# A change to a kernel

A Trainium2 kernel in raw Bass for eight cores. Each change is traced through the code before it is run; then its result is given, and at the end why.

## The inputs

From the reference program:

~~~python
kernel_name = 'mk_sandwich_d1_jaxref_2048_1a94cc'
~~~

The reference program's inputs, by name, type and shape, before any split over the cores:

~~~text
L0_attn_x: float32 [4, 4096, 2048]
L0_attn_wq: float32 [2048, 2048]
L0_attn_wk: float32 [512, 2048]
L0_attn_wv: float32 [512, 2048]
L0_attn_wo: float32 [2048, 2048]
L0_ffn_gate_w: float32 [8, 2048]
L0_ffn_gate_b: float32 [8]
L0_ffn_W1: float32 [8, 1024, 2048]
L0_ffn_W2: float32 [8, 2048, 1024]
L0_ffn_W3: float32 [8, 1024, 2048]
L0_ffn_Ws1: float32 [1024, 2048]
L0_ffn_Ws2: float32 [2048, 1024]
L0_ffn_Ws3: float32 [1024, 2048]
~~~

## The kernel

This version passes the check below. Parts that the changes do not touch are left out, as marked.

~~~python
import numpy as np
import ml_dtypes
from contextlib import ExitStack
import concourse.bass as bass
import concourse.mybir as mybir
from concourse.bass_utils import run_bass_kernel_spmd
F32 = mybir.dt.float32
BF16 = mybir.dt.bfloat16
I32 = mybir.dt.int32
AF = mybir.ActivationFunctionType
ALU = mybir.AluOpType
AX = mybir.AxisListType
B, S, D = 4, 4096, 2048
H, HKV, DH = 16, 4, 128
NKVG = H // HKV
CHUNK = 128
GRP = 512
TPG = GRP // 128
EPS = 1e-5
NEXP = 8
I_IN = 1024
SIZES = (768, 768, 768, 768, 512, 512, 384, 256, 256, 256, 128, 128, 128)
ORDER = (4, 10, 0, 7, 1, 11, 2, 8, 3, 12, 5, 9, 6)
NSLOT = len(SIZES)
# ... lines 25 to 33 stand in the diff
P13 = [j for j in PIECES if j < 8]
P2 = [j for j in PIECES if j >= 8]
NVS = 6
NEG_BIG = 1.0e30
NPRE, NMAIN = 4, 4
NG = NPRE + NMAIN
TP, TM = NPRE * GRP, NMAIN * GRP
NTILE = TM // 128
# ... lines 42 to 50 left out
def decay_tables():
    f32 = np.float32
    i = np.arange(1, H + 1, dtype=f32)
    lam = np.exp2((f32(-8.0) * i / f32(H)).astype(f32))
    r = np.arange(CHUNK, dtype=f32)
    dd = np.zeros((CHUNK, H * CHUNK), f32)
    qd = np.zeros((CHUNK, H * CHUNK), f32)
    kd = np.zeros((CHUNK, H), f32)
    kp = np.zeros((CHUNK, NPRE * TPG * H), f32)
    bb = np.zeros(H, f32)
    for h in range(H):
# ... lines 62 to 66 left out
        for c in range(NPRE * TPG):
            kp[:, c * H + h] = np.exp((-lam[h] * (f32(TP) - f32(1.0) - f32(c * CHUNK) - r)).astype(f32))
# ... lines 69 to 72 left out
    at, cols = {}, []
    def put(name, a):
        at[name] = sum(c.shape[1] for c in cols)
# ... lines 76 to 85 left out
SLOTS = [(sum(SIZES[:i]), SIZES[i], i) for i in ORDER]
# ... lines 87 to 93 left out
HALVES = {12: (1, 1, 2, 2, 2, 2, 1, 1), 10: (1, 1, 1, 2, 1, 2, 1, 1), 8: (1,) * 8,
          6: (1, 1, 1, 0, 1, 1, 1, 0), 4: (0, 1, 0, 1, 0, 1, 0, 1), 2: (0, 0, 0, 1, 0, 0, 0, 1)}
def block_number(kind, ga, i):
    first = ga * 8 if ga < NPRE else NPRE * 8 + (ga - NPRE) * 24
    return first + {"k": 0, "v": 4, "q": 8}[kind] + i
# ... lines 99 to 109 left out
        self.sem = sem
# ... lines 111 to 113 left out
    def up(self, *key, by=1):
        self.n += by
        self.value[key] = self.n
        return by
    def at(self, *key):
        return self.known[key] if self.known else 1
def build_program(known):
    nc = bass.Bass("TRN2", target_bir_lowering=False)
    signals = {}
    def din(name, shape, dtype=F32):
        return nc.dram_tensor(name, list(shape), dtype, kind="ExternalInput")
    x_in = din("x", (TM, D))
    xpre_in = din("xpre", (TP, D))
    wq_in = din("wq", (H * 128, D))
    wk_in = din("wk", (128, 16 * 512))
    wv_in = din("wv", (128, 16 * 512))
    wo_in = din("wo", (4, 128, H * 512))
# ... lines 131 to 141 left out
    cosm = din("cosm", (NMAIN, 128, GRP))
    sinm = din("sinm", (NMAIN, 128, GRP))
    ddiag_in = din("ddiag", (CHUNK, H * CHUNK))
    qdec_in = din("qdec", (CHUNK, H * CHUNK))
    kdm_in = din("kdm", (CHUNK, H))
    kdp_in = din("kdp", (CHUNK, NPRE * TPG * H))
    ident_in = din("ident", (128, 128), BF16)
    out_d = nc.dram_tensor("out", [TM, D], F32, kind="ExternalOutput")
    scr_x2 = nc.dram_tensor("scr_x2", [TM, D], F32, kind="Internal")
    scr_xn2 = nc.dram_tensor("scr_xn2", [TM, D], BF16, kind="Internal")
# ... lines 152 to 154 left out
    scr_y = nc.dram_tensor("scr_y", [ROWS, D], F32, kind="Internal")
    scr_o = nc.dram_tensor("scr_o", [NTILE, 128, H * 128], BF16, kind="Internal")
    scr_wq = nc.dram_tensor("scr_wq", [H * 128, D], BF16, kind="Internal")
    with ExitStack() as OUT:
        e = OUT.enter_context
        def signal(name):
            s = Signal(e(nc.semaphore(name)), known.get(name, {}))
            signals[name] = s
            return s
# ... lines 164 to 167 left out
        d_sin = [signal(f"d_sin{i}") for i in range(2)]
        d_x = [signal(f"d_x{i}") for i in range(3)]
        d_wqcv = [signal(f"d_wqcv{i}") for i in range(8)]
        d_wq = [signal(f"d_wq{i}") for i in range(NWQ)]
# ... lines 172 to 178 stand in the diff
        d_zero = signal("d_zero")
# ... lines 180 to 186 stand in the diff
        d_out = [signal(f"d_out{i}") for i in range(4)]
        pe_tp = signal("pe_tp")
        pe_d = signal("pe_d")
        pe_st = signal("pe_st"); pe_u = signal("pe_u")
        pe_s = signal("pe_s"); pe_o = signal("pe_o")
        pe_op = signal("pe_op"); pe_lg = signal("pe_lg")
        pe_hs = signal("pe_hs"); pe_rk = signal("pe_rk")
# ... lines 194 to 203 left out
        a_ag = signal("a_ag"); a_r = signal("a_r")
        a_hs = signal("a_hs"); a_h = signal("a_h"); a_y = signal("a_y"); a_out = signal("a_out")
        g_rope = signal("g_rope"); g_qt = signal("g_qt")
        g_vs = signal("g_vs"); g_x2 = signal("g_x2")
# ... lines 208 to 210 left out
        ident_s = e(nc.sbuf_tensor("ident_s", [128, 128], BF16))
# ... lines 212 to 216 left out
        zero_i = e(nc.sbuf_tensor("zero_i", [128, NCOL], I32))
# ... lines 218 to 220 left out
        def tensors(stack, t, specs, tag):
            for name, n, cols, dt in specs:
                made = [stack.enter_context(nc.sbuf_tensor(f"{tag}_{name}{i}", [128, cols], dt))
                        for i in range(n)]
                t[name] = made if n > 1 else made[0]
        A, Bt, C = {}, {}, {}
        with ExitStack() as PA:
            tensors(PA, A, (
                ("kfm", 1, HKV * GRP, BF16), ("v", 1, TPG * 512, BF16), ("ktok", 1, TPG * 512, BF16),
                ("vs", NVS, 512, BF16)), "a")
            with ExitStack() as first:
                tensors(first, A, (("q", 2, 4 * GRP, BF16), ("qt", 2, 4 * GRP, BF16)), "a")
            with ExitStack() as second:
                tensors(second, A, (("vsp", 4, 2048, BF16),), "a")
            tensors(PA, A, (
# ... lines 236 to 240 left out
                ("ddiag", 1, H * 128, BF16), ("qdec", 1, H * 128, BF16),
                ("kdm", 1, H, F32), ("kdp", 1, NPRE * TPG * H, F32),
                ("xn1T1", 1, 16 * GRP, BF16), ("wq", NWQ, D, BF16), ("wk", 1, 16 * 512, BF16),
                ("xn1T0", 1, 16 * GRP, BF16), ("x", 3, D, F32), ("xn1", 2, D, BF16),
                ("wv", 1, 16 * 512, BF16)), "a")
# ... lines 246 to 264 stand in the diff
                    ("q1", 128, F32), ("q2", 128, F32), ("q3", 128, F32),
                    ("small", 64, F32), ("rem", (NSLOT + 1) * 8, F32), ("dl", NSLOT * 8, F32),
                    ("ex", NSLOT, F32),
                    ("addr", 2 * NTILE, I32), ("row", 2 * NTILE, I32), ("tk", NCOL, I32),
                    ("i13", NSLOT * 8, I32), ("i2", NSLOT * 4, I32),
                    ("j13", NSLOT * len(P13), I32), ("j2", NSLOT * len(P2), I32)):
# ... lines 271 to 280 stand in the diff
        def _(sy):
            def load_x(n):
                src, row = (xpre_in, n * 128) if n < 16 else (x_in, (n - 16) * 128)
                if n >= 3:
                    sy.wait_ge(a_ln.sem, a_ln.at("a", n - 3))
                sy.dma_start(out=A["x"][n % 3][:], in_=src.ap()[row:row + 128, :]).then_inc(
                    d_x[n % 3].sem, d_x[n % 3].up(n, by=16))
            def load_rope(ga):
                c_in, s_in, g = (cosp, sinp, ga) if ga < NPRE else (cosm, sinm, ga - NPRE)
                if ga >= 2:
                    last = ("k", ga - 2, 3) if ga - 2 < NPRE else ("q", ga - 2, H - 1)
                    sy.wait_ge(v_d.sem, v_d.at(block_number(*last)))
                sy.dma_start(out=A["cos"][ga % 2][:], in_=c_in.ap()[g]).then_inc(
                    d_cos[ga % 2].sem, d_cos[ga % 2].up(ga, by=16))
                sy.dma_start(out=A["sin"][ga % 2][:], in_=s_in.ap()[g]).then_inc(
                    d_sin[ga % 2].sem, d_sin[ga % 2].up(ga, by=16))
            def load_wq(ga, h):
                if ga == NPRE:
                    sy.wait_ge(d_wqcv[h // 2].sem, d_wqcv[h // 2].at(h // 2))
                if h >= NWQ:
                    sy.wait_ge(pe_d.sem, pe_d.at(block_number("q", ga, h - NWQ)))
                elif ga > NPRE:
                    sy.wait_ge(pe_d.sem, pe_d.at(block_number("q", ga - 1, h + H - NWQ)))
                sy.dma_start(out=A["wq"][h % NWQ][:], in_=scr_wq.ap()[h * 128:(h + 1) * 128, :]).then_inc(
                    d_wq[h % NWQ].sem, d_wq[h % NWQ].up(ga, h, by=16))
            def store_o(ga, bk):
                g = ga - NPRE
                sy.wait_ge(a_o.sem, a_o.at(unit_number(ga, bk, TPG - 1)))
                sy.dma_start(out=scr_o.ap()[g * TPG:(g + 1) * TPG].rearrange("c p n -> p c n")[
                    :, :, bk * 512:(bk + 1) * 512],
                    in_=A["o"][bk % 2][:].rearrange("p (c n) -> p c n", c=TPG)).then_inc(
                        d_ost[bk % 2].sem, d_ost[bk % 2].up(ga, bk, by=16))
            def load_og(t):
                if t < 3:
                    sy.wait_ge(pe_d.sem, pe_d.at(block_number("k", NG - 1, 3)))
                    for i in range(2):
                        sy.wait_ge(d_ost[i].sem, d_ost[i].at(NPRE, 2 + i))
                else:
                    sy.wait_ge(pe_op.sem, pe_op.at(t - 3, 3))
# ... lines 320 to 322 left out
                sy.dma_start(out=Bt["og"][t % 3][:], in_=scr_o.ap()[t]).then_inc(
                    d_og[t % 3].sem, d_og[t % 3].up(t, by=16))
            def load_xb(t):
                if t == 0:
# ... lines 327 to 336 stand in the diff
            load_rope(0)
            sy.dma_start(out=A["kdp"][:], in_=kdp_in.ap()).then_inc(d_kdp.sem, d_kdp.up("t", by=16))
            for n in range(3, 8):
                load_x(n)
            load_rope(1)
            sy.dma_start(out=A["kdm"][:], in_=kdm_in.ap()).then_inc(d_kdm.sem, d_kdm.up("t", by=16))
            sy.dma_start(out=gb_s[:], in_=gb_in.ap()).then_inc(d_gb.sem, d_gb.up("gb", by=16))
            sy.dma_start(out=rtab[:], in_=rtab_in.ap()).then_inc(d_rtab.sem, d_rtab.up("t", by=16))
            sy.dma_start(out=tokid[:], in_=tokid_in.ap()).then_inc(d_tokid.sem, d_tokid.up("t", by=16))
            sy.dma_start(out=tri[:], in_=tri_in.ap()).then_inc(d_tri.sem, d_tri.up("t", by=16))
            sy.wait_ge(v_init.sem, v_init.at("zero"))
            sy.dma_start(out=scr_tok.ap().rearrange("(p c) o -> p (c o)", p=128), in_=zero_i[:]).then_inc(
                d_zero.sem, d_zero.up("t", by=16))
            for ga in range(NPRE):
                for n in range(4 * ga + 8, min(4 * ga + 12, NX + 3)):
                    load_x(n)
                load_rope(ga + 2)
            for h in range(NWQ):
                load_wq(NPRE, h)
            for ga in range(NPRE, NG):
                more = ga + 1 < NG
                if ga + 1 < NG and ga + 1 > NPRE + 1:
                    load_rope(ga + 1)
                x_at = {0: (4 * ga + 7, 4 * ga + 8), 5: (4 * ga + 9,), 9: (4 * ga + 10,)}
                for s in range(H):
                    for n in x_at.get(s, ()):
                        if n < 4 * NG:
                            load_x(n)
                    if s + NWQ < H:
                        load_wq(ga, s + NWQ)
                    elif more:
                        load_wq(ga + 1, s + NWQ - H)
                    if s == 0 and ga > NPRE:
                        store_o(ga - 1, 3)
                    if s % 4 == 0 and s > 4:
                        store_o(ga, s // 4 - 2)
# ... lines 373 to 386 stand in the diff
                sy.dma_start(out=scr_xn2.ap()[t * 128:(t + 1) * 128, :], in_=Bt["xn2"][t % 2][:]).then_inc(
                    d_xn2st[t % 2].sem, d_xn2st[t % 2].up(t, by=16))
            sy.wait_ge(d_scat.sem, d_scat.at(NTILE - 1, 1))
            sy.dma_start(out=C["tk"][:], in_=scr_tok.ap().rearrange("(p c) o -> p (c o)", p=128)).then_inc(
                d_tk.sem, d_tk.up("t", by=16))
            def load_x2(t):
                if t >= 4:
                    sy.wait_ge(d_out[t % 4].sem, d_out[t % 4].at(t - 4))
                sy.dma_start(out=C["x2b"][t % 4][:], in_=scr_x2.ap()[t * 128:(t + 1) * 128, :]).then_inc(
                    d_x2b[t % 4].sem, d_x2b[t % 4].up(t, by=16))
            for s, dq, tt in Y_ORDER:
                n = y_number(s, dq, tt)
                if (s, dq, tt) == (NSLOT - 1, 0, 0):
# ... lines 400 to 405 stand in the diff
                    sy.wait_ge(a_y.sem, a_y.at(n))
                else:
                    sy.wait_ge(v_y.sem, v_y.at(n))
                row = SLOTS[s][0] + tt * 128
                sy.dma_start(out=scr_y.ap()[row:row + 128, dq * 512:(dq + 1) * 512],
                             in_=C["y"][n % NY][:]).then_inc(
                    d_yst[n % NY].sem, d_yst[n % NY].up(n, by=16))
            for n in range(len(Y_ORDER) - NY, len(Y_ORDER)):
                sy.wait_ge(d_yst[n % NY].sem, d_yst[n % NY].at(n))
            load_x2(2)
            for t in range(NTILE):
# ... lines 417 to 419 left out
                sy.dma_start(out=out_d.ap()[t * 128:(t + 1) * 128, :], in_=C["x2b"][t % 4][:]).then_inc(
                    d_out[t % 4].sem, d_out[t % 4].up(t, by=16))
# ... lines 422 to 424 left out
        def _(g_):
            def table(dst, src, sig):
                g_.dma_start(out=dst, in_=src).then_inc(sig.sem, sig.up("t", by=16))
# ... lines 428 to 431 left out
            def convert_wq(i):
                g_.dma_start(out=scr_wq.ap()[i * 256:(i + 1) * 256, :],
                             in_=wq_in.ap()[i * 256:(i + 1) * 256, :]).then_inc(
                    d_wqcv[i].sem, d_wqcv[i].up(i, by=16))
            conv = [0]
            def convert(n):
                for _ in range(n):
# ... lines 439 to 448 left out
                    g_.dma_start(out=dst.rearrange("r (h c) -> (r h) c", h=2),
                                 in_=src.rearrange("r (h c) -> (r h) c", h=2)).then_inc(
                        d_cv[j].sem, d_cv[j].up(e_, by=16))
            def rope_add(kind, ga, i, dst):
                r = rope_number(kind, ga, i)
                g_.wait_ge(v_d.sem, v_d.at(block_number(kind, ga, i)))
                g_.tensor_tensor(dst, A["rt1"][r % 2][:], A["rt2"][r % 2][:], ALU.add).then_inc(
                    g_rope.sem, g_rope.up(r))
            def scaled_main(n):
# ... lines 458 to 462 left out
                g_.wait_ge(v_d.sem, v_d.at(block_number("v", ga, c)))
# ... lines 464 to 469 left out
            for ga in range(NG):
                pre = ga < NPRE
                for kv in range(HKV):
                    if ga:
                        g_.wait_ge(pe_tp.sem, pe_tp.at("k", ga - 1, 1))
# ... lines 475 to 477 left out
                if pre:
                    for c in range(TPG):
# ... lines 480 to 483 left out
                        g_.wait_ge(v_d.sem, v_d.at(block_number("v", ga, c)))
                        dec = A["kdp"][:, (ga * TPG + c) * H:(ga * TPG + c + 1) * H]
# ... lines 486 to 502 left out
                for s in range(H):
# ... lines 504 to 506 left out
                    if i == 0:
# ... lines 508 to 510 left out
                        elif u == 0:
# ... lines 512 to 518 left out
                        A["qdec"][:, s * 128:(s + 1) * 128].rearrange(
                            "p (r i) -> p r i", r=1).broadcast_to([128, TPG, 128]), ALU.mult).then_inc(
                        g_qt.sem, g_qt.up(ga, s))
                    if s < 12:
                        scaled_main(unit_number(ga, bk + 1, i))
# ... lines 524 to 547 stand in the diff
            for i in range(2):
                g_.wait_ge(d_xn2st[i].sem, d_xn2st[i].at(NTILE - 2 + i))
            g_.wait_ge(v_r.sem, v_r.at("addr"))
            g_.wait_ge(d_zero.sem, d_zero.at("t"))
            g_.wait_ge(d_tokid.sem, d_tokid.at("t"))
            for t in range(NTILE):
                for k in range(2):
                    g_.indirect_dma_start(
                        out=scr_tok.ap(),
                        out_offset=bass.IndirectOffsetOnAxis(
                            ap=C["addr"][:, k * NTILE + t:k * NTILE + t + 1], axis=0),
                        in_=tokid[:, t:t + 1], in_offset=None).then_inc(
# ... lines 560 to 572 stand in the diff
                else:
                    s, j = (q - NRING - 8) // 12, (q - NRING - 8) % 12
                    if j < 8:
                        g_.wait_ge(pe_h.sem, pe_h.at(s, j, NBLK[s] - 1, 3))
                    else:
                        g_.wait_ge(pe_y.sem, pe_y.at(y_number(s, j - 8, SLOTS[s][1] // 128 - 1)))
            g_.wait_ge(d_tk.sem, d_tk.at("t"))
            for i in range(min(4, SLOTS[0][1] // 128)):
                gather_x(0, i)
# ... lines 582 to 591 stand in the diff
                        g_.wait_ge(d_cv[j].sem, d_cv[j].at(NEXP - 1))
                    if j in PIECES:
                        name, part, src = ("j13", P13, wb13) if j < 8 else ("j2", P2, wb2)
                        n, c0 = len(part), part.index(j)
# ... lines 596 to 598 left out
                    g_.indirect_dma_start(
                        out=C["ring"][q % NRING][:], out_offset=None, in_=src.ap(),
                        in_offset=bass.IndirectOffsetOnAxis(ap=ix, axis=0)).then_inc(
                        d_ring[q % NRING].sem, d_ring[q % NRING].up("r", s, j, by=16))
            for dq in range(4):
                q = 8 + 12 * NSLOT + dq
                ring_free(q)
                g_.dma_start(out=C["ring"][q % NRING][:],
                             in_=ws2f.ap()[dq * 128:(dq + 1) * 128, :]).then_inc(
                    d_ring[q % NRING].sem, d_ring[q % NRING].up("s2", dq, by=16))
            def gather_y(t):
                for k in range(2):
                    g_.indirect_dma_start(
                        out=C["yg"][k][t % NYG][:], out_offset=None, in_=scr_y.ap(),
                        in_offset=bass.IndirectOffsetOnAxis(
                            ap=C["row"][:, k * NTILE + t:k * NTILE + t + 1], axis=0)).then_inc(
                        d_yg[k][t % NYG].sem, d_yg[k][t % NYG].up(t, by=16))
            for n in range(len(Y_ORDER) - NY, len(Y_ORDER)):
                g_.wait_ge(d_yst[n % NY].sem, d_yst[n % NY].at(n))
            g_.wait_ge(pe_h.sem, pe_h.at(NSLOT - 1, 7, NBLK[NSLOT - 1] - 1, 3))
            for t in range(NYG):
                gather_y(t)
            for t in range(NTILE):
                g_.wait_ge(a_out.sem, a_out.at(t))
                g_.wait_ge(d_x2b[t % 4].sem, d_x2b[t % 4].at(t))
                g_.tensor_tensor(C["x2b"][t % 4][:], C["x2b"][t % 4][:], C["yg"][0][t % NYG][:],
                                 ALU.add).then_inc(g_out.sem, g_out.up(t))
# ... lines 626 to 629 left out
        def _(t_):
# ... lines 631 to 635 left out
            def transpose_x(n, half):
# ... lines 637 to 639 left out
                for kk in range(8):
                    k = half * 8 + kk
                    inst = t_.transpose(psT[:, kk * 128:(kk + 1) * 128],
                                        A["xn1"][n % 2][:, k * 128:(k + 1) * 128], ident_s[:])
                inst.then_inc(pe_tp.sem, pe_tp.up("a", n, half))
# ... lines 645 to 648 left out
            def project_k(ga, kv, ks):
# ... lines 650 to 657 left out
                if ks[-1] == 15:
                    inst.then_inc(pe_d.sem, pe_d.up(n))
            def project_v(ga, tt, ks):
# ... lines 661 to 668 left out
                if ks[-1] == 15:
                    inst.then_inc(pe_d.sem, pe_d.up(n))
            def project_q(ga, h):
# ... lines 672 to 678 left out
                inst.then_inc(pe_d.sem, pe_d.up(n))
# ... lines 680 to 710 left out
            def outputs(ga, bk, c):
# ... lines 712 to 715 left out
                t_.wait_ge(v_d.sem, v_d.at(block_number("v", ga, c)))
# ... lines 717 to 727 left out
            def transpose_k(ga, cp):
# ... lines 729 to 737 left out
                inst.then_inc(pe_tp.sem, pe_tp.up("k", ga, cp))
# ... lines 739 to 792 left out
            def transpose_b(t, half):
# ... lines 794 to 800 left out
                inst.then_inc(pe_tp.sem, pe_tp.up("b", t, half))
                tp_reader.append((v_tp, ("b", t, half)))
            def gate(t):
                t_.wait_ge(v_tp.sem, v_tp.at("b", t, 1))
                if t == 0:
                    t_.wait_ge(d_gw.sem, d_gw.at("t"))
                    t_.wait_ge(v_m.sem, v_m.at(unit_number(NG - 1, 3, 3)))
# ... lines 808 to 813 left out
            t_.wait_ge(v_d.sem, v_d.at(block_number("q", NG - 1, H - 1)))
            for t in range(NTILE):
                for dq in range(4):
                    n = t * 4 + dq
                    if n >= 6:
                        t_.wait_ge(a_ag.sem, a_ag.at((n - 6) // 4, (n - 6) % 4))
# ... lines 820 to 831 left out
                    inst.then_inc(pe_op.sem, pe_op.up(t, dq))
# ... lines 833 to 836 left out
            def shared(ic, tg, which):
                n = ic * NMAIN + tg
                bank = (4, 0, 2)[n % 3] + which
                if n >= 3:
                    p = ((n - 3) // NMAIN, (n - 3) % NMAIN)
                    if which == 0:
# ... lines 843 to 845 left out
                elif n:
                    t_.wait_ge(a_ag.sem, a_ag.at(NTILE - 1, 3))
                for k in range(16):
                    inst = t_.matmul(
                        ps[bank][:, :],
                        C["ring"][ic][:, which * 2048 + k * 128:which * 2048 + (k + 1) * 128],
                        C["xnh"][:, k * TM + tg * 512:k * TM + (tg + 1) * 512],
                        start=(k == 0), stop=(k == 15))
                inst.then_inc(pe_hs.sem, pe_hs.up(ic, tg, 1 + 2 * which))
            t_.wait_ge(a_ag.sem, a_ag.at(NTILE - 2, 3))
            for ic in range(8):
                t_.wait_ge(d_ring[ic].sem, d_ring[ic].at("s13", ic))
                for tg in range(NMAIN):
# ... lines 859 to 886 left out
                                         start=(j == 0), stop=(j == NTILE - 1))
                    inst.then_inc(pe_rk.sem, pe_rk.up("count"))
            nhalf = [0]
            def transpose_half():
# ... lines 891 to 897 stand in the diff
                    t_.wait_ge(v_tp.sem, v_tp.at("b", NTILE - 1, 1))
# ... lines 899 to 905 stand in the diff
            for s, (base, rows, place) in enumerate(SLOTS):
                nxt = SLOTS[s + 1][1] // 64 if s + 1 < NSLOT else 0
                w = rows // NBLK[s]
                t_.wait_ge(v_tp.sem, v_tp.at("x", tiles_before(s + 1) - 1, 1))
                for ic in range(8):
                    q = 8 + 12 * s + ic
                    t_.wait_ge(d_ring[q % NRING].sem, d_ring[q % NRING].at("r", s, ic))
                    for nb in range(NBLK[s]):
                        u = h_number(s, ic, nb)
                        pp = (u % 2) * 2
                        for which in range(2):
                            if u < 2:
                                t_.wait_ge(v_hs.sem, v_hs.at(7, NMAIN - 1))
                            elif which == 0:
# ... lines 920 to 922 left out
                            for k in range(16):
                                inst = t_.matmul(
                                    ps[pp + which][:, 0:w],
                                    C["ring"][q % NRING][
                                        :, which * 2048 + k * 128:which * 2048 + (k + 1) * 128],
# ... lines 928 to 936 stand in the diff
                    if dq == 0:
                        t_.wait_ge(v_h.sem, v_h.at(h_number(s, 7, NBLK[s] - 1)))
                    for tt in range(rows // 128):
                        n = y_number(s, dq, tt)
                        if n == 0:
                            t_.wait_ge(v_r.sem, v_r.at("addr"))
                        elif n >= 3 and (n - 3) % 2 == 0:
                            t_.wait_ge(a_y.sem, a_y.at(n - 3))
                        elif n >= 3:
                            t_.wait_ge(v_y.sem, v_y.at(n - 3))
                        for ic in range(8):
                            inst = t_.matmul(
                                ps[4 + n % 3][:, :],
                                C["hT"][:, ic * rows + tt * 128:ic * rows + (tt + 1) * 128],
                                C["ring"][q % NRING][:, ic * 512:(ic + 1) * 512],
# ... lines 952 to 958 left out
            for t in range(NTILE):
                for dq in range(4):
                    q = 8 + 12 * NSLOT + dq
                    n = t * 4 + dq
                    if t == 0:
                        t_.wait_ge(d_ring[q % NRING].sem, d_ring[q % NRING].at("s2", dq))
                    if n >= 7:
                        t_.wait_ge(v_out.sem, v_out.at("z", (n - 7) // 4, (n - 7) % 4))
                    for ic in range(8):
                        inst = t_.matmul(ps[n % 7][:, :],
                                         C["hs"][:, ic * TM + t * 128:ic * TM + (t + 1) * 128],
                                         C["ring"][q % NRING][:, ic * 512:(ic + 1) * 512],
# ... lines 971 to 973 left out
        def _(v):
# ... lines 975 to 993 left out
            def rope(kind, ga, i):
# ... lines 995 to 1000 left out
                v.wait_ge(pe_d.sem, pe_d.at(n))
# ... lines 1002 to 1027 left out
            def transposed_x(n, half):
                dv = A["xn1T"][n // TPG % 2][:].rearrange("p (k t) -> p k t", k=16)
                if n % TPG == 0 and half == 0 and n >= 2 * TPG:
                    v.wait_ge(pe_d.sem, pe_d.at(block_number("v", n // TPG - 2, 3)))
                v.wait_ge(pe_tp.sem, pe_tp.at("a", n, half))
# ... lines 1033 to 1042 left out
            for ga in range(NG):
# ... lines 1044 to 1052 left out
                for tt in range(TPG):
# ... lines 1054 to 1056 left out
                    v.wait_ge(pe_d.sem, pe_d.at(n))
# ... lines 1058 to 1085 left out
            def transposed_b(t, half):
                dv = Bt["xn2T"][:].rearrange("p (k t) -> p k t", k=16)
                if t == 0 and half == 0:
                    v.wait_ge(d_ost[0].sem, d_ost[0].at(NG - 1, 2))
                    v.wait_ge(d_ost[1].sem, d_ost[1].at(NG - 1, 3))
                    v.wait_ge(pe_o.sem, pe_o.at(unit_number(NG - 1, 3, 3)))
                v.wait_ge(pe_tp.sem, pe_tp.at("b", t, half))
# ... lines 1093 to 1095 left out
            def stats_b(t):
                v.wait_ge(g_x2.sem, g_x2.at(t))
                stats("b", t, Bt["ag"][t % 3], (2 * t + 1) % 8)
            for t in range(NTILE):
                slot = 2 * t % 8
                for dq in range(4):
                    v.wait_ge(pe_op.sem, pe_op.at(t, dq))
# ... lines 1103 to 1108 left out
                inst.then_inc(v_st.sem, v_st.up("bn", "ag", t))
# ... lines 1110 to 1133 left out
            def shared_h(count):
                for _ in range(count):
# ... lines 1136 to 1139 left out
                    v.wait_ge(pe_hs.sem, pe_hs.at(ic, tg, 3))
# ... lines 1141 to 1234 left out
            def transposed_half(s):
# ... lines 1236 to 1238 left out
                if i == 0 and half == 0:
                    if s >= 2:
                        v.wait_ge(pe_h.sem, pe_h.at(s - 2, 7, NBLK[s - 2] - 1, 3))
                    else:
                        v.wait_ge(pe_hs.sem, pe_hs.at(7, NMAIN - 1, 3))
                v.wait_ge(pe_tp.sem, pe_tp.at("x", n, half))
# ... lines 1245 to 1250 left out
            for s, (base, rows, place) in enumerate(SLOTS):
                nxt = SLOTS[s + 1][1] // 64 if s + 1 < NSLOT else 0
                w = rows // NBLK[s]
                for ic in range(8):
                    if ic == 0 and s:
                        v.wait_ge(pe_y.sem, pe_y.at(y_number(s, 0, 0) - 1))
                    for nb in range(NBLK[s]):
                        u = h_number(s, ic, nb)
                        v.wait_ge(a_h.sem, a_h.at(u))
                        v.wait_ge(pe_h.sem, pe_h.at(s, ic, nb, 3))
                        c0 = ic * rows + nb * w
                        v.tensor_tensor(C["hT"][:, c0:c0 + w], C["silu"][u % 2][:, 0:w],
                                        ps[(u % 2) * 2 + 1][:, 0:w], ALU.mult).then_inc(
                            v_h.sem, v_h.up(u))
# ... lines 1265 to 1267 left out
                for dq in range(4):
                    for tt in range(rows // 128):
# ... lines 1270 to 1273 left out
                        if n >= NY:
                            v.wait_ge(d_yst[n % NY].sem, d_yst[n % NY].at(n - NY))
                        v.tensor_copy(C["y"][n % NY][:], ps[4 + n % 3][:, :]).then_inc(
                            v_y.sem, v_y.up(n))
            for t in range(NTILE):
# ... lines 1279 to 1281 left out
                for dq in range(4):
# ... lines 1283 to 1285 left out
                    v.scalar_tensor_tensor(y1[:, cs], y1[:, cs], wtok[:, t:t + 1], ps[n % 7][:, :],
                                           ALU.mult, ALU.add).then_inc(
                        v_out.sem, v_out.up("z", t, dq))
                v.wait_ge(v_out.sem, v_out.n)
                v.scalar_tensor_tensor(y1[:], y2[:], wtok[:, NTILE + t:NTILE + t + 1], y1[:],
                                       ALU.mult, ALU.add).then_inc(v_out.sem, v_out.up("s", t))
# ... lines 1292 to 1296 left out
        def _(a):
# ... lines 1298 to 1314 left out
            def apply_x(n):
                if n >= 2:
                    a.wait_ge(pe_tp.sem, pe_tp.at("a", n - 2, 1))
# ... lines 1318 to 1320 left out
            def transposed_x(n, half):
                dv = A["xn1T"][n // TPG % 2][:].rearrange("p (k t) -> p k t", k=16)
                if n % TPG == 0 and half == 0 and n >= 2 * TPG:
                    ga = n // TPG - 2
                    last = ("v", ga, 3) if ga < NPRE else ("q", ga, H - 1)
                    a.wait_ge(pe_d.sem, pe_d.at(block_number(*last)))
                a.wait_ge(pe_tp.sem, pe_tp.at("a", n, half))
# ... lines 1328 to 1354 left out
            def transposed_k(ga):
                for cp in range(TPG // 2):
                    a.wait_ge(pe_tp.sem, pe_tp.at("k", ga, cp))
# ... lines 1358 to 1406 left out
            def apply_b(t):
                if t >= 2:
                    a.wait_ge(pe_tp.sem, pe_tp.at("b", t - 2, 1))
                    a.wait_ge(d_xn2st[t % 2].sem, d_xn2st[t % 2].at(t - 2))
                scales("b", t, (2 * t + 1) % 8)
                apply(Bt["xn2"][t % 2][:], Bt["ag"][t % 3][:], (2 * t + 1) % 8).then_inc(
                    a_ln.sem, a_ln.up("b", t))
            for t in range(NTILE):
# ... lines 1415 to 1418 left out
                for dq in range(4):
# ... lines 1420 to 1422 left out
                    apply(Bt["ag"][t % 3][:, cs], ps[(t * 4 + dq) % 6][:, :], 2 * t % 8).then_inc(
                        a_ag.sem, a_ag.up(t, dq))
# ... lines 1425 to 1427 left out
            for ic in range(8):
                for tg in range(NMAIN):
                    n = ic * NMAIN + tg
                    a.wait_ge(pe_hs.sem, pe_hs.at(ic, tg, 1))
                    if n >= 2:
                        a.wait_ge(v_hs.sem, v_hs.at((n - 2) // NMAIN, (n - 2) % NMAIN))
                    a.activation(C["silu"][n % 2][:], ps[(4, 0, 2)[n % 3]][:, :], AF.Silu).then_inc(
                        a_hs.sem, a_hs.up(ic, tg))
            for s, (base, rows, place) in enumerate(SLOTS):
                w = rows // NBLK[s]
                for ic in range(8):
                    for nb in range(NBLK[s]):
                        u = h_number(s, ic, nb)
                        a.wait_ge(pe_h.sem, pe_h.at(s, ic, nb, 1))
                        if u >= 2:
                            a.wait_ge(v_h.sem, v_h.at(u - 2))
                        else:
                            a.wait_ge(v_hs.sem, v_hs.at(7, NMAIN - 2 + u))
                        a.activation(C["silu"][u % 2][:, 0:w], ps[(u % 2) * 2][:, 0:w], AF.Silu).then_inc(
                            a_h.sem, a_h.up(u))
                for dq in range(4):
                    for tt in range(rows // 128):
# ... lines 1450 to 1453 left out
                        if n >= NY:
                            a.wait_ge(d_yst[n % NY].sem, d_yst[n % NY].at(n - NY))
                        a.activation(C["y"][n % NY][:], ps[4 + n % 3][:, :], AF.Copy).then_inc(
# ... lines 1457 to 1462 left out
def _stage_inputs(L0_attn_x, wq, wk, wv, wo, gate_w, gate_b, W1, W2, W3, Ws1, Ws2, Ws3):
    dd, qd, kd, kp, _ = decay_tables()
# ... lines 1465 to 1506 left out
def kernel(L0_attn_x, L0_attn_wq, L0_attn_wk, L0_attn_wv, L0_attn_wo,
# ... lines 1508 to 1516 left out
    _, counted = build_program({})
    nc, _ = build_program(counted)
# ... lines 1519 to 1524 left out
~~~

## The check

Each version is built for the chip and then run in the instruction-level simulator with its race detector on. The run must end, and the outputs must be finite and agree with the reference within bounds. A version can fail by a data race, a semaphore race, a deadlock, NaN or inf, wrong values, a read of memory that it has not written, or a refusal by the build. The simulator fills memory that was never written with NaN and refuses most reads of bytes that still belong to an earlier tile.

## Change 1, to the kernel above

~~~diff
--- before.py
+++ after.py
@@ -25,9 +25,10 @@
 ROWS = sum(SIZES)
 NCOL = ROWS // 128
 ROWS0 = max(SIZES[i] for i in ORDER[0::2])
-ROWS1 = 512
+ROWS1 = max(SIZES[i] for i in ORDER[1::2])
 NY = 12
 NYG = 4
+NXG = 6
 NRING = 8
 NWQ = 4
 PIECES = (0, 3, 6, 9)
@@ -172,7 +173,7 @@
         d_ost = [signal(f"d_ost{i}") for i in range(2)]
         d_wo = [signal(f"d_wo{i}") for i in range(4)]
         d_og = [signal(f"d_og{i}") for i in range(3)]
-        d_xb = [signal(f"d_xb{i}") for i in range(3)]
+        d_xb = [signal(f"d_xb{i}") for i in range(2)]
         d_x2st = [signal(f"d_x2st{i}") for i in range(3)]
         d_xn2st = [signal(f"d_xn2st{i}") for i in range(2)]
         d_rtab = signal("d_rtab"); d_tokid = signal("d_tokid"); d_tri = signal("d_tri")
@@ -180,7 +181,7 @@
         d_cv = {j: signal(f"d_cv{j}") for j in PIECES}
         d_ring = [signal(f"d_ring{i}") for i in range(NRING)]
         d_scat = signal("d_scat"); d_tk = signal("d_tk")
-        d_xg = [signal(f"d_xg{i}") for i in range(4)]
+        d_xg = [signal(f"d_xg{i}") for i in range(NXG)]
         d_yst = [signal(f"d_yst{i}") for i in range(NY)]
         d_yg = [[signal(f"d_yg{k}{i}") for i in range(NYG)] for k in range(2)]
         d_x2b = [signal(f"d_x2b{i}") for i in range(4)]
@@ -246,19 +247,20 @@
         A["xn1T"] = [A["xn1T0"], A["xn1T1"]]
         with ExitStack() as PB:
             tensors(PB, Bt, (
-                ("xn2T", 1, 16 * TM, BF16), ("xn2", 2, D, BF16), ("ag", 3, D, F32), ("x", 3, D, F32),
-                ("og", 3, H * 128, BF16), ("pad", 1, 1568, BF16), ("wo", 4, H * 512, BF16)), "b")
+                ("xn2T", 1, 16 * TM, BF16), ("xn2", 2, D, BF16), ("ag", 3, D, F32), ("x", 2, D, F32),
+                ("pad", 1, 3680, BF16), ("og", 3, H * 128, BF16), ("wo", 4, H * 512, BF16),
+                ("ring0", 1, 4096, BF16)), "b")
         with ExitStack() as PC:
             with ExitStack() as second:
                 tensors(second, C, (("xgT0", 1, 16 * ROWS0, BF16), ("xgT1", 1, 16 * ROWS1, BF16),
-                                    ("y", NY, 512, F32)), "c")
+                                    ("xgB", 2, D, BF16), ("y", NY, 512, F32)), "c")
             with ExitStack() as third:
                 tensors(third, C, (("yg0", 3, D, F32), ("x2b0", 2, D, F32), ("yg1", 1, D, F32),
                                    ("x2b1", 2, D, F32)), "c")
             tensors(PC, C, (("under_x", 1, 16 * TM, BF16), ("hs", 1, 8 * TM, BF16)), "c")
             with ExitStack() as fourth:
                 tensors(fourth, C, (("big", 1, NSLOT * 128, F32),), "c")
-            tensors(PC, C, (("hT", 1, 8 * ROWS0, BF16), ("xg", 4, D, BF16), ("silu", 2, 512, F32)), "c")
+            tensors(PC, C, (("hT", 1, 8 * ROWS0, BF16), ("xgA", 4, D, BF16), ("silu", 2, 512, F32)), "c")
             for name, cols, dt in (
                     ("lg", 128, F32), ("p", 128, F32), ("bs", 128, F32), ("t1", 128, F32),
                     ("t2", 128, F32), ("m1", 128, F32), ("m2", 128, F32), ("ms", 128, BF16),
@@ -271,10 +273,12 @@
                 tensors(PC, C, ((name, 1, cols, dt),), "c")
             with ExitStack() as fifth:
                 tensors(fifth, C, (("yg2", 4, D, F32),), "c")
-            tensors(PC, C, (("ring", NRING, 4096, BF16),), "c")
+            tensors(PC, C, (("ring", NRING - 1, 4096, BF16),), "c")
         C["xgT"] = [C["xgT0"], C["xgT1"]]
         C["yg"] = [C["yg0"][0:2] + C["yg2"][0:2], [C["yg0"][2], C["yg1"]] + C["yg2"][2:4]]
         C["x2b"] = C["x2b0"] + C["x2b1"]
+        C["xg"] = C["xgA"] + C["xgB"]
+        C["ring"] = [Bt["ring0"]] + C["ring"]
         C["xnh"] = Bt["xn2T"]
         block = e(nc.Block())
         @block.sync
@@ -327,10 +331,10 @@
                     sy.wait_ge(pe_d.sem, pe_d.at(block_number("q", NG - 1, H - 1)))
                     sy.wait_ge(g_qt.sem, g_qt.at(NG - 1, H - 1))
                     sy.wait_ge(g_vs.sem, g_vs.at(unit_number(NG - 1, 3, TPG - 1)))
-                elif t >= 3:
-                    sy.wait_ge(g_x2.sem, g_x2.at(t - 3))
-                sy.dma_start(out=Bt["x"][t % 3][:], in_=x_in.ap()[t * 128:(t + 1) * 128, :]).then_inc(
-                    d_xb[t % 3].sem, d_xb[t % 3].up(t, by=16))
+                elif t >= 2:
+                    sy.wait_ge(g_x2.sem, g_x2.at(t - 2))
+                sy.dma_start(out=Bt["x"][t % 2][:], in_=x_in.ap()[t * 128:(t + 1) * 128, :]).then_inc(
+                    d_xb[t % 2].sem, d_xb[t % 2].up(t, by=16))
             sy.dma_start(out=ident_s[:], in_=ident_in.ap()).then_inc(d_tab.sem, d_tab.up("id", by=16))
             for n in range(3):
                 load_x(n)
@@ -373,14 +377,15 @@
                     if not more and s in (8, 9, 10):
                         load_og(s - 8)
                 store_o(ga, 2)
-            for t in range(3):
+            for t in range(2):
                 load_xb(t)
             store_o(NG - 1, 3)
             for t in range(NTILE):
                 if t + 3 < NTILE:
                     load_og(t + 3)
-                    load_xb(t + 3)
                 sy.wait_ge(g_x2.sem, g_x2.at(t))
+                if t + 2 < NTILE:
+                    load_xb(t + 2)
                 sy.dma_start(out=scr_x2.ap()[t * 128:(t + 1) * 128, :], in_=Bt["ag"][t % 3][:]).then_inc(
                     d_x2st[t % 3].sem, d_x2st[t % 3].up(t, by=16))
                 sy.wait_ge(a_ln.sem, a_ln.at("b", t))
@@ -400,6 +405,7 @@
                     for i in range(3):
                         sy.wait_ge(d_x2st[i].sem, d_x2st[i].at(max(t for t in range(NTILE) if t % 3 == i)))
                     sy.wait_ge(pe_h.sem, pe_h.at(NSLOT - 2, 7, NBLK[NSLOT - 2] - 1, 3))
+                    sy.wait_ge(pe_tp.sem, pe_tp.at("x", NCOL - 1, 1))
                     load_x2(0)
                     load_x2(1)
                 if n % 2 == 0:
@@ -524,24 +530,27 @@
                     if ga == NG - 1 and s in (1, 4, 7, 10):
                         dq = s // 3
                         if dq == 0:
-                            g_.wait_ge(pe_d.sem, pe_d.at(block_number("q", NG - 2, H - 1)))
+                            g_.wait_ge(pe_d.sem, pe_d.at(block_number("v", NG - 1, TPG - 1)))
                             g_.wait_ge(pe_tp.sem, pe_tp.at("a", 4 * NG - 1, 1))
-                        if dq == 3:
-                            g_.wait_ge(pe_d.sem, pe_d.at(block_number("v", NG - 1, TPG - 1)))
                         g_.dma_start(out=Bt["wo"][dq][:], in_=wo_in.ap()[dq]).then_inc(
                             d_wo[dq].sem, d_wo[dq].up("w", by=16))
                     if s in (1, 4, 7, 10, 13) and ga + 1 < NG:
                         convert(1)
-            for t in range(NTILE):
-                g_.wait_ge(d_xb[t % 3].sem, d_xb[t % 3].at(t))
-                g_.wait_ge(a_ag.sem, a_ag.at(t, 3))
-                g_.tensor_tensor(Bt["ag"][t % 3][:], Bt["ag"][t % 3][:], Bt["x"][t % 3][:],
-                                 ALU.add).then_inc(g_x2.sem, g_x2.up(t))
-            for ic in range(8):
-                if ic % 2 == 0:
-                    g_.wait_ge(pe_op.sem, pe_op.at(NTILE - 1, ic // 2))
+            def load_s13(ic):
                 g_.dma_start(out=C["ring"][ic][:], in_=ws13f.ap()[ic * 128:(ic + 1) * 128, :]).then_inc(
                     d_ring[ic].sem, d_ring[ic].up("s13", ic, by=16))
+            for t in range(NTILE):
+                if t == 1:
+                    g_.wait_ge(pe_d.sem, pe_d.at(block_number("v", NG - 1, TPG - 1)))
+                    load_s13(0)
+                g_.wait_ge(d_xb[t % 2].sem, d_xb[t % 2].at(t))
+                g_.wait_ge(a_ag.sem, a_ag.at(t, 3))
+                g_.tensor_tensor(Bt["ag"][t % 3][:], Bt["ag"][t % 3][:], Bt["x"][t % 2][:],
+                                 ALU.add).then_inc(g_x2.sem, g_x2.up(t))
+            for ic in range(1, 8):
+                if ic == 1 or ic % 2 == 0:
+                    g_.wait_ge(pe_op.sem, pe_op.at(NTILE - 1, ic // 2))
+                load_s13(ic)
             convert(NEXP * len(PIECES) - conv[0])
             for i in range(3):
                 g_.wait_ge(d_x2st[i].sem, d_x2st[i].at(max(t for t in range(NTILE) if t % 3 == i)))
@@ -560,13 +569,15 @@
                         d_scat.sem, d_scat.up(t, k, by=16))
             def gather_x(s, i):
                 n = tiles_before(s) + i
-                if n >= 4:
-                    g_.wait_ge(pe_tp.sem, pe_tp.at("x", n - 4, 1))
+                if n >= NXG:
+                    g_.wait_ge(pe_tp.sem, pe_tp.at("x", n - NXG, 1))
+                elif n == 4:
+                    g_.wait_ge(pe_hs.sem, pe_hs.at(7, NMAIN - 1, 3))
                 col = SLOTS[s][0] // 128 + i
                 g_.indirect_dma_start(
-                    out=C["xg"][n % 4][:], out_offset=None, in_=scr_xn2.ap(),
+                    out=C["xg"][n % NXG][:], out_offset=None, in_=scr_xn2.ap(),
                     in_offset=bass.IndirectOffsetOnAxis(ap=C["tk"][:, col:col + 1], axis=0)).then_inc(
-                    d_xg[n % 4].sem, d_xg[n % 4].up(n, by=16))
+                    d_xg[n % NXG].sem, d_xg[n % NXG].up(n, by=16))
             def ring_free(q):
                 if q - NRING < 8:
                     g_.wait_ge(pe_hs.sem, pe_hs.at(q - NRING, NMAIN - 1, 3))
@@ -582,10 +593,8 @@
             g_.wait_ge(v_r.sem, v_r.at("index"))
             for s, (base, rows, place) in enumerate(SLOTS):
                 for j in range(12):
-                    if 4 <= j < 8 and s + 1 < NSLOT and j - 4 < SLOTS[s + 1][1] // 128:
+                    if 4 <= j < 10 and s + 1 < NSLOT and j - 4 < SLOTS[s + 1][1] // 128:
                         gather_x(s + 1, j - 4)
-                    if j >= 10 and s + 1 < NSLOT and j - 6 < SLOTS[s + 1][1] // 128:
-                        gather_x(s + 1, j - 6)
                     q = 8 + 12 * s + j
                     ring_free(q)
                     if s == 0 and j in PIECES:
@@ -891,7 +900,7 @@
                 n, half = nhalf[0] // 2, nhalf[0] % 2
                 nhalf[0] += 1
                 if half == 0:
-                    t_.wait_ge(d_xg[n % 4].sem, d_xg[n % 4].at(n))
+                    t_.wait_ge(d_xg[n % NXG].sem, d_xg[n % NXG].at(n))
                 if n or half:
                     t_.wait_ge(v_tp.sem, v_tp.at("x", n - 1 + half, 1 - half))
                 else:
@@ -899,7 +908,7 @@
                 for kk in range(8):
                     k = half * 8 + kk
                     inst = t_.transpose(psT[:, kk * 128:(kk + 1) * 128],
-                                        C["xg"][n % 4][:, k * 128:(k + 1) * 128], ident_s[:])
+                                        C["xg"][n % NXG][:, k * 128:(k + 1) * 128], ident_s[:])
                 inst.then_inc(pe_tp.sem, pe_tp.up("x", n, half))
             for _ in range(SLOTS[0][1] // 64):
                 transpose_half()
@@ -928,9 +937,10 @@
                                     C["xgT"][s % 2][:, k * rows + nb * w:k * rows + (nb + 1) * w],
                                     start=(k == 0), stop=(k == 15))
                             inst.then_inc(pe_h.sem, pe_h.up(s, ic, nb, 1 + 2 * which))
-                    if nxt:
-                        for _ in range(HALVES[nxt][ic]):
-                            transpose_half()
+                            if nxt and which == 0 and nb == 0 and HALVES[nxt][ic] == 2:
+                                transpose_half()
+                    if nxt and HALVES[nxt][ic]:
+                        transpose_half()
                 for dq in range(4):
                     q = 8 + 12 * s + 8 + dq
                     t_.wait_ge(d_ring[q % NRING].sem, d_ring[q % NRING].at("r", s, 8 + dq))
~~~

### Trace

1. The diff, in order:
   - `ROWS1` becomes `max(SIZES[i] for i in ORDER[1::2])`, and `NXG = 6` is new.
   - `d_xb` goes from 3 to 2 semaphores, `d_xg` from 4 to `NXG`.
   - The Bt layout changes: `x` has 2 tiles, `pad` grows to 3680 and moves before `og`, `ring0` comes last.
   - The C layout changes: `xgB` joins the `second` stack, `xg` becomes `xgA`, `ring` has `NRING - 1` tiles. Then `C["ring"] = [Bt["ring0"]] + C["ring"]`.
   - sync: `load_xb` runs modulo 2 with its wait moved, and `load_x2` gains a `pe_tp` wait.
   - gpsimd: one wait guards all `wo` loads, `load_s13(0)` is issued early, `gather_x` runs modulo 6 and is placed at j = 4 to 9.
   - PE: `transpose_half` uses `NXG`, and one half moves inside the `which` loop.

2. `ROWS1`. `ORDER[1::2]` is 10, 7, 11, 8, 12, 9, with sizes 128, 256, 128, 256, 128, 256, so `ROWS1` = 256. Odd slots are exactly these, and `xgT1` of 16*256 columns holds each one. It loses 16*256*2 = 8192 bytes; `xgB` adds 2*4096 = 8192. The `second` stack is 24576 + 8192 + 8192 + 24576 = 65536, exactly the size of `under_x`.

3. Bt offsets from the common base, in bytes: `xn2T` 0, `xn2` 65536, `ag` 73728, `x` 98304 to 114688, `pad` to 122048, `og` to 134336, `wo` to 199872, `ring0` to 208064. The constants below the base and part of A are left out, so the total cannot be formed; the verdict does not rest on it.

4. C offsets: `hs` 65536, `hT` 98304, `xgA` 110592, `silu` 126976, the small tables from 131072. These add up to about 7.8 KB, so `ring` begins at R, about 138.9 KB. Seven tiles end at R + 57344, about 196.3 KB. Does the tail meet `ring0` at 199872? No, there are more than 3 KB between them.

5. `load_xb` modulo 2. For t = 2 it waits `g_x2.at(0)`, and gpsimd's add of tile 0 is the last reader of `x[0]`; for t = 15 it waits `g_x2.at(13)`. gpsimd's read uses the same slot and `d_xb[t % 2]`. In the sync loop `load_xb(t + 2)` follows the wait for `g_x2.at(t)`. No cycle: tile t + 1 was loaded one trip earlier.

6. `load_s13(0)` and the `wo` loads. `ring0` at 199872 lies over the end of A, where `wv` is the last tile. The wait `pe_d.at(block_number("v", NG - 1, TPG - 1))` covers the last `wv` reader. Ring tiles 1 to 7 lie over `wo`: tile 1 over `wo[0]`, 2 over `wo[0]` and `wo[1]`, 4 over `wo[1]` and `wo[2]`, 6 over `wo[2]` and `wo[3]`. The loop waits op 0 at ic = 1, op 1 at 2, op 2 at 4, op 3 at 6, which matches if block dq reads `wo[dq]`; the matmul lines are left out.

7. `xgB`, 32768 to 40960, lies inside `xnh`. Tile n = 4 is the first written there, by `gather_x(1, 0)` at s = 0, j = 4. It waits `pe_hs.at(7, NMAIN - 1, 3)`, the last shared matmul on `xnh`; n = 5 follows on the same queue. Later `x2b[1]` takes the same bytes: `load_x2(1)` follows the new wait `pe_tp.at("x", NCOL - 1, 1)`, after the last transpose. That closes both ends.

8. Gather placement. The largest next slot has 6 tiles, given by j = 4 to 9. Tile n waits for transpose n - 6, which precedes the current slot's transposes or is among the earlier ones. Before j = 9 the ring waits reach only `pe_h(s, 0, ...)`, which needs tile 0 at most. No cycle. Moving one half between the two `which` matmul groups keeps the order of halves, and its `v_tp` wait refers to the half before it.

9. Who else names ring bytes? `yg2`, in the `fifth` stack, is allocated where the C ring starts: `("yg2", 4, D, F32)`, four tiles of 8192 bytes at R, R + 8192, R + 16384, R + 24576. Ring tiles are also 4096 * 2 = 8192 bytes. In the old code these were `ring[0..3]`. In the new code the tile at R is `C["ring"][1]`, because `ring0` was put in front, so `yg2[0..3]` are `ring[1..4]`.

10. Is `ring[4]` in use when `yg2[3]` is written? The last weights are loaded at `q = 8 + 12 * NSLOT + dq` = 164 + dq, and 164 % 8 = 4, so dq = 0 to 3 fill `ring[4..7]`. PE's final loop reads `C["ring"][q % NRING]` for every t in 0..15, so `ring[4]` (dq = 0) is live through the whole output loop. Under the old numbering `yg2` held `ring[0..3]`, disjoint from 4 to 7.

11. Who writes `yg2[3]`? `C["yg"][1]` is `[yg0[2], yg1] + yg2[2:4]`, so `C["yg"][1][3]` is `yg2[3]`. `gather_y(3)` with k = 1 writes it at 3 % 4 = 3, in `for t in range(NYG)`. Before that gpsimd waits only for the last `d_yst` stores and `pe_h.at(NSLOT - 1, 7, ...)`. Neither covers the `s2` load of dq = 0, nor PE's later reads of it. Both DMAs are issued from gpsimd, but the Trainium skill's DMA page says that the same engine or queue does not order two DMAs; only a completion semaphore does.

12. Could a printed wait still close it? PE waits `d_ring[4].at("s2", 0)`, which orders only its reads after the weight load, not before the gather. The gather's own semaphore `d_yg[1][3]` goes to the consumers of `yg`. PE's last read of `ring[4]` is at t = 15, while the gather is issued before the t loop of gpsimd even starts. Tile 7 of yg (t = 7) would write there again. So one load, one gather and PE's reads share 8192 bytes, and nothing orders the gather after the load or after PE's reads. `yg2[0..2]` over `ring[1..3]` close: q = 161 to 163 are w2 pieces of the last slot, and the y stores follow their readers.

13. Ranking. The overlap of `yg2[3]` with `ring[4]` holds on every schedule, since the address and the missing wait are fixed. With the race detector on, it should be reported as unordered accesses to SBUF. The other moved buffers close on their printed waits, so a data race is the forecast.

Verdict before the run: it fails with a data race (chance of passing: 4 in 100).

### Result

The version failed with a data race.

~~~text
RaceCondition: Single-core race (core 0)
WRITE(c_yg23) without proper synchronization with prior op READ(c_ring3) which is PE instruction #12289, but this WRITE is only synchronized with PE instructions through #12256. The current op is SDMA packets on SWDGE queue 0 (qPoolDynamic) engines 0,1,2,3,4,5,6,7,8,9,10,11,12,13,14,15 (#300 on engine 0).
Prior Instruction I-16612 :  PE Matmult out=[dt.float32@ps4_set:[[512, 128], [1, 512]]] in=[dt.bfloat16@c_ring3_set:[[4096, 128], [1, 512]], dt.bfloat16@c_hs0_set+128:[[16384, 128], [1, 128]]] start_tensor_calc=True stop_tensor_calc=False tile_size=(128, 128) tile_position=(0, 0) 
Current Instruction I-2333 :  PL DMACopy out=[dt.float32@c_yg23_set:[[2048, 128], [1, 2048]]] in=[dt.float32@scr_y_set:[[2048, 5632], [1, 2048]], dt.int32@c_row0_set+19:[[32, 128], [1, 1]], R[Pool_last_index]] queue=qPoolDynamic mode=Copy oob_is_err=True cce_op=AluOpType.bypass single_packet=False ant_dge_precooked=False  update:S[d_yg13]+=16
~~~

## Trying a fix

Steps 9 to 12 found it: c_yg23 is yg2[3], c_ring3 is C["ring"][4], c_row0+19 is k = 1, t = 3, and ps4 with hs0+128 is the output loop at t = 1, dq = 0. The fourth tile belongs on free C["ring"][0], Bt's ring0.

~~~diff
--- before.py
+++ after.py
@@ -249,6 +249,8 @@
             tensors(PB, Bt, (
                 ("xn2T", 1, 16 * TM, BF16), ("xn2", 2, D, BF16), ("ag", 3, D, F32), ("x", 2, D, F32),
-                ("pad", 1, 3680, BF16), ("og", 3, H * 128, BF16), ("wo", 4, H * 512, BF16),
-                ("ring0", 1, 4096, BF16)), "b")
+                ("pad", 1, 3680, BF16), ("og", 3, H * 128, BF16), ("wo", 4, H * 512, BF16)), "b")
+            with ExitStack() as sixth:
+                tensors(sixth, Bt, (("yg3", 1, D, F32),), "b")
+            tensors(PB, Bt, (("ring0", 1, 4096, BF16),), "b")
         with ExitStack() as PC:
             with ExitStack() as second:
@@ -273,8 +275,8 @@
                 tensors(PC, C, ((name, 1, cols, dt),), "c")
             with ExitStack() as fifth:
-                tensors(fifth, C, (("yg2", 4, D, F32),), "c")
+                tensors(fifth, C, (("yg2", 3, D, F32),), "c")
             tensors(PC, C, (("ring", NRING - 1, 4096, BF16),), "c")
         C["xgT"] = [C["xgT0"], C["xgT1"]]
-        C["yg"] = [C["yg0"][0:2] + C["yg2"][0:2], [C["yg0"][2], C["yg1"]] + C["yg2"][2:4]]
+        C["yg"] = [C["yg0"][0:2] + C["yg2"][0:2], [C["yg0"][2], C["yg1"], C["yg2"][2], Bt["yg3"]]]
         C["x2b"] = C["x2b0"] + C["x2b1"]
         C["xg"] = C["xgA"] + C["xgB"]
~~~

The new tile and ring0 both take 8192 bytes at the same stack point, so the space total stays. C["ring"][0] to [3] last hold q = 160 to 163. The last slot has 3 row tiles and 12 y tiles, which equals NY, so the d_yst waits cover all readers of those weights. The s2 weights stay in C["ring"][4] to [7]. The risk left is a fault in the output loop, whose reuse waits are partly left out. Chance of passing: 91 in 100.

The patched version passed the check.

The pass confirms that moving `C["yg"][1][3]` onto `ring0`'s bytes ends the reported race, and that the output loop, the forecast's remaining risk, is clean in the simulator; the patched version was not run on a chip. It cures the fault by placement: no wait is added, and all of the change, the early `load_s13(0)` included, stays. That `d_yst` covers the last weights' readers rests partly on the left-out `Y_ORDER`.

## Why change 1 failed

The checker's rule decides the case: a compute engine's read of SBUF bytes and a DMA's write to the same bytes need an order through waits or an explicit drain, whatever names the tensors carry. The message applies that rule, and the overlap itself is in the printed layout. The old kernel was safe because slots 0 to 3 held w2 pieces whose readers had finished before the y stores that gpsimd waits for.

A chip would be harmed too (not run): PE would multiply by gathered rows as weights.

The trace in hindsight. The forecast was right, with the real cause: steps 9 to 12 decided it, and they hold.

Step 1 miscounts: two waits, one on `pe_d` and one on `pe_tp`, guard the `wo` loads; the verdict does not turn on it. Step 6 rests on left-out lines for the layout of A and for which `wo` block each matmul reads; step 12's rewrite at t = 7 rests on a left-out call. The patched version keeps the changes of steps 2 to 8, so their doubts are settled for the simulator only. The pass shows no second fault behind the first.

To carry over. When a list of buffers gains a tile at its front, recompute which index each overlaid tile now covers, and check the live range of that index against the waits before the overlay's first write.
